# A change to a kernel

A Trainium2 kernel in raw Bass. Each change is traced through the code before it is run; then its result is given, and at the end why.

## The inputs

From the reference program:

~~~python
kernel_name = 'mk_hybrid_d2_jaxref_r8_3f3c28'
~~~

The reference program's inputs, by name, type and shape:

~~~text
L0_attn_a_x: float32 [4, 1024, 128]
L0_attn_a_W_in: float32 [128, 128]
L0_attn_a_b_in: float32 [128]
L0_attn_a_log_A: float32 [16, 8]
L0_attn_a_B_p: float32 [16, 8]
L0_attn_a_C_p: float32 [16, 8]
L0_attn_a_W_out: float32 [128, 128]
L0_attn_a_b_out: float32 [128]
L0_attn_a_gamma: float32 [128]
L0_attn_a_beta: float32 [128]
L0_attn_b_Wq: float32 [128, 128]
L0_attn_b_bq: float32 [128]
L0_attn_b_Wk: float32 [128, 128]
L0_attn_b_bk: float32 [128]
L0_attn_b_Wv: float32 [128, 128]
L0_attn_b_bv: float32 [128]
L0_ffn_gate: float32 [128, 8]
L0_ffn_experts_w1: float32 [8, 128, 512]
L0_ffn_experts_w2: float32 [8, 512, 128]
L0_ffn_experts_w3: float32 [8, 128, 512]
L1_attn_a_Wq: float32 [128, 128]
L1_attn_a_bq: float32 [128]
L1_attn_a_Wk: float32 [128, 128]
L1_attn_a_bk: float32 [128]
L1_attn_a_Wv: float32 [128, 128]
L1_attn_a_bv: float32 [128]
L1_attn_a_Wp: float32 [128, 128]
L1_attn_a_bp: float32 [128]
L1_attn_a_rel_bias_table: float32 [32, 16]
L1_attn_b_w_qkv: float32 [128, 3072]
L1_attn_b_w_out: float32 [1024, 128]
L1_attn_b_ln_g: float32 [128]
L1_attn_b_ln_b: float32 [128]
L1_attn_b_mem_beta: float32 [1, 16, 1, 1]
L1_ffn_w_router: float32 [128, 4]
L1_ffn_w_v: float32 [4, 128, 1024]
L1_ffn_w_proj: float32 [4, 512, 128]
~~~

## The kernel

This version passes the check below. Parts that the changes do not touch are left out, as marked.

~~~python
from contextlib import ExitStack
import concourse.bass as bass
from concourse import mybir
F32 = mybir.dt.float32
U32 = mybir.dt.uint32
I32 = mybir.dt.int32
ALU = mybir.AluOpType
ACT = mybir.ActivationFunctionType
AX_X = mybir.AxisListType.X
P = 128
BATCH, SEQ = 4, 1024
NT = BATCH * SEQ // P
# ... lines 13 to 19 left out
    def sb(self, name, shape, dt=F32):
        return self.ctx.enter_context(self.nc.sbuf_tensor(f"{self.prefix}_{name}", shape, dt))
    def ps(self, name, shape, dt=F32):
# ... lines 23 to 45 left out
def bl(ap, n):
    return ap.unsqueeze(2).to_broadcast([ap.shape[0], ap.shape[1], n])
# ... lines 48 to 51 left out
class Norm:
# ... lines 53 to 60 left out
    def dve_rstd(self, dve):
        dve.wait_ge(self.std_ready, 1)
        self.nc.vector.reciprocal(self.RS[:], self.std[:]).then_inc(self.rs_ready, 1)
        dve.wait_ge(self.rs_ready, 1)
    def dve_rows(self, c):
        for k in range(CT):
            n = c * CT + k
            last = self.nc.vector.tensor_scalar(self.xn[:, k, :], tile_of(self.g.X, n),
                                                tile_of(self.g.MV, n)[:, 0:1], self.RS[:, bass.ds(n, 1)],
                                                ALU.subtract, ALU.mult)
# ... lines 71 to 73 left out
        last = nc.vector.bn_stats(raw[:, k, :], tile_of(g.X, c * CT + k))
    ch.link(last)
    for k in range(CT):
        last = nc.vector.bn_aggr(g.mv4[:, k, :], raw[:, k, :])
    ch.link(last)
    return nc.vector.tensor_copy(g.MV[:, bass.ds(c * CT, CT), :], g.mv4[:])
def ssm_layer(nc, g, x, w_in_t, b_in, log_a, b_p, c_p, w_out_t, b_out, gamma, beta):
    with ExitStack() as ctx:
# ... lines 82 to 101 left out
        made, params_turned, params_ready, e_ready, setup = (s.sem(n) for n in ("made", "params_turned", "params_ready", "e_ready", "setup"))
# ... lines 103 to 110 left out
        with nc.Block() as block:
# ... lines 112 to 211 left out
            def _(pe):
# ... lines 213 to 224 left out
                def output_bias(c):
                    if c >= 2:
                        pe.wait_ge(z_ready, c - 1)
                    nc.tensor.matmul(ps_o[c % 2][:], g.ones[0:1, :], bc(brow[:], CT),
                                     start=True, stop=False, skip_group_check=True)
                def output(c):
                    pe.wait_ge(y_ready, c + 1)
                    for k in range(CT):
                        last = nc.tensor.matmul(ps_o[c % 2][:, k, :], y[:, c % 2, k * P:k * P + P], woc[:], start=False, stop=True,
                                                skip_group_check=True)
# ... lines 235 to 256 left out
            def _(dve):
# ... lines 258 to 266 left out
                def input_scale(k):
                    lo, hi = GROUPS[k][0] * CT, GROUPS[k][1] * CT
                    dve.wait_ge(std_in, k + 1)
                    nc.vector.reciprocal(RS[:, lo:hi], std[:, lo:hi]).then_inc(rs_in, 1)
                    dve.wait_ge(rs_in, k + 1)
                    nc.vector.scalar_tensor_tensor(NB[:, lo:hi], g.MV[:, lo:hi, 0], -1.0, RS[:, lo:hi], ALU.mult, ALU.mult).then_inc(nb_in, 1)
                def constants():
# ... lines 274 to 277 left out
                    nc.vector.reciprocal(cols[:, 4:5], cols[:, 7:8]).then_inc(setup, 1)
# ... lines 279 to 300 left out
                def output_scale(c):
# ... lines 302 to 304 left out
                    nc.vector.reciprocal(ro[:, c % 2, :], so[:, c % 2, :]).then_inc(ro_ready, 1)
# ... lines 306 to 351 left out
def expert_layer(nc, g, name, experts, top, weights, gate_w, up_of, down, result=None):
# ... lines 353 to 356 left out
    SLOTS = K + E - 1
# ... lines 358 to 362 left out
    with ExitStack() as ctx:
# ... lines 364 to 389 left out
        held, past_mid, tok, second, spare = (s.sb(n, [P, SLOTS]) for n in ("held", "past_mid", "tok", "second", "spare"))
# ... lines 391 to 401 left out
        ps = s.ps("ps", [P, 8, 512])
# ... lines 403 to 405 left out
        names = ("std_ready", "made", "steps_made", "later_ready", "ids_ready", "chain", "xn_ready", "xn_stored", "xn_turned", "xt_ready",
                 "gate_ready", "lg_ready", "lg_copied", "lg_turned", "hots_ready", "ranks_ready", "gap_ready", "ex_ready", "tiles_ready", "signs_ready", "halves_ready", "coded_ready", "summed", "sums_ready", "codes_ready", "experts_ready", "table_ready", "place_ready",
                 "up_copied", "x_turned", "xst_ready", "g_ready", "u_ready", "silu_ready", "hid_ready", "y_ready", "y_copied",
                 "first_added", "pool_first", "weighted", "x_ready", "x_added")
        S = {n: s.sem(n) for n in names}
# ... lines 411 to 422 left out
        with nc.Block() as block:
            @block.sync
            def _(sp):
# ... lines 426 to 435 left out
                if result is not None:
                    for c in range(NC_):
                        if pool_adds(c):
                            sp.wait_ge(S["x_ready"], c + 1 if top == 2 else c // 2 + 1)
# ... lines 440 to 444 left out
            def _(pool):
# ... lines 446 to 469 left out
                pool.sem_inc(S["made"], 1)
# ... lines 471 to 488 left out
                for c in range(NC_):
                    if pool_adds(c):
# ... lines 491 to 500 left out
                        nc.gpsimd.tensor_tensor(xc, xc, got[:, top - 1, c * CT:c * CT + CT, :], ALU.add).then_inc(S["x_ready"], 1)
            @block.scalar
            def _(act):
# ... lines 504 to 536 left out
                def up_weights(n):
                    e = nc.values_load(table_e[0:1, n:n + 1], engines=(mybir.EngineType.Activation,), min_val=0, max_val=E - 1,
                                       skip_runtime_bounds_check_because="table_e counts the experts that end before a slot and is cut at E - 1 by VectorE")
                    if n >= WS:
                        act.wait_ge(S["u_ready"], n - WS + 1)
# ... lines 542 to 560 left out
            def _(pe):
# ... lines 562 to 612 left out
                def up(n, first, bank):
                    for j in range(IB):
                        last = nc.tensor.matmul(ps[:, bank, j * P:j * P + P], up_w[:, n % WS, first + j * P:first + j * P + P], xst[:, n % 2, :], start=True, stop=True)
# ... lines 616 to 627 left out
                for n in range(SLOTS):
# ... lines 629 to 635 left out
                    up(n, CHUNK, 2 + n % 2).then_inc(S["u_ready"], 1)
# ... lines 637 to 644 left out
            def _(dve):
                ch = Chain(dve, S["chain"])
                dve.wait_ge(S["std_ready"], 1)
                ch.link(nc.vector.reciprocal(rstd[:], std[:]))
                for c in range(NC_):
                    for t in range(c * CT, c * CT + CT):
                        last = nc.vector.tensor_scalar(xn[:, t, :], g.X[:, t, :], g.MV[:, t, 0:1], rstd[:, t:t + 1], ALU.subtract, ALU.mult)
# ... lines 652 to 656 left out
                for b in range(2):
                    dve.wait_ge(S["lg_turned"], b + 1)
                    half = slice(b * (NT // 2), b * (NT // 2) + NT // 2)
                    for r in range(top):
                        here = lg[:, half] if r else ps_l[:, half]
                        if r:
                            ch.link(nc.vector.scalar_tensor_tensor(lg[:, half], hot[:, 0, half], -3.0e38, ps_l[:, half], ALU.mult, ALU.add))
                        ch.link(nc.vector.tensor_reduce(best[:, r, half], here, AX_X, ALU.max))
                        ch.link(nc.vector.tensor_tensor(is_best[:, half], here, bl(best[:, r, half], E), ALU.is_equal))
                        ch.link(nc.vector.tensor_tensor(is_best[:, half], is_best[:, half], bc(countdown[:], NT // 2), ALU.mult))
                        ch.link(nc.vector.tensor_reduce(first[:, half], is_best[:, half], AX_X, ALU.max))
                        ch.link(nc.vector.tensor_tensor(hot[:, r, half], bc(countdown[:], NT // 2), bl(first[:, half], E), ALU.is_equal))
                if top == 2:
                    nc.vector.tensor_tensor(hots[:], hot[:, 0], hot[:, 1], ALU.add).then_inc(S["hots_ready"], 1)
                    nc.vector.tensor_tensor(wsum[:], best[:, 1], best[:, 0], ALU.subtract).then_inc(S["gap_ready"], 1)
# ... lines 672 to 679 left out
                ch.link(nc.vector.tensor_scalar(tiles[:], tiles[:], HALF, None, ALU.subtract))
                ch.link(nc.vector.tensor_tensor_scan(done[:], g.ones[:, 0:E], tiles[:], 0.0, ALU.mult, ALU.add))
                nc.vector.tensor_tensor(rank[:], upto[:], ps_rank, ALU.add)
                ch.link(nc.vector.scalar_tensor_tensor(start[:], done[:], -63.5 / P, tiles[:], ALU.add, ALU.subtract))
                ch.link(nc.vector.scalar_tensor_tensor(rank[:], bl(start[:], NT), float(P), rank[:], ALU.mult, ALU.add))
# ... lines 685 to 689 left out
                ch.link(nc.vector.tensor_scalar(tile_no[:], tile_no[:], HALF, None, ALU.subtract))
# ... lines 691 to 694 left out
                for k in range(K):
                    times = code_twice if by_vector(k) else code
                    nc.vector.tensor_scalar(coded[:, k, :], slot_hf[:], tile_all[:, k:k + 1], times[:, k % NT:k % NT + 1], ALU.is_equal, ALU.mult).then_inc(S["coded_ready"], 1)
                    if by_vector(k):
                        nc.vector.tensor_scalar(signs[:, k, :], col_id[:], rows_of[:, k:k + 1], 0.5, ALU.is_lt, ALU.subtract).then_inc(S["halves_ready"], 1)
                ch.link(nc.vector.tensor_tensor(past[:], bl(slot_id[0:1, :], E), bc(done[0:1], SLOTS), ALU.is_ge))
# ... lines 701 to 711 left out
                ch.link(nc.vector.scalar_tensor_tensor(tok[:], held[:], float(MID), past_mid[:], ALU.add, ALU.add))
                nc.vector.tensor_copy(token_at[:], tok[:]).then_inc(S["table_ready"], 1)
                ch.link(nc.vector.scalar_tensor_tensor(spare[:], held[:], 0.0, spare_row[:], ALU.is_equal, ALU.mult))
                if top == 2:
                    ch.link(nc.vector.tensor_scalar(second[:], codes[:, 1], 0.0, float(TOKENS), ALU.not_equal, ALU.mult))
                    ch.link(nc.vector.tensor_tensor(tok[:], tok[:], second[:], ALU.add))
                nc.vector.tensor_tensor(result_at[:], tok[:], spare[:], ALU.add).then_inc(S["place_ready"], 1)
                if top == 2:
                    dve.wait_ge(S["ex_ready"], 1)
                    ch.link(nc.vector.tensor_scalar_add(wsum[:], ex[:], 1.0))
                    ch.link(nc.vector.reciprocal(w_all[:, 0, :], wsum[:]))
                    ch.link(nc.vector.tensor_tensor(w_all[:, 1, :], w_all[:, 0, :], ex[:], ALU.mult))
                def hidden(n):
                    dve.wait_ge(S["silu_ready"], n + 1)
                    dve.wait_ge(S["u_ready"], n + 1)
# ... lines 727 to 750 left out
                def measure(c):
                    if pool_adds(c):
                        dve.wait_ge(S["x_ready"], c + 1 if top == 2 else c // 2 + 1)
# ... lines 754 to 768 left out
def landmark_layer(nc, g, wq, bq, wk, bk, wv, bv):
# ... lines 770 to 775 left out
    with ExitStack() as ctx:
# ... lines 777 to 792 left out
        loaded, made, spread = (s.sem(n) for n in ("loaded", "made", "spread"))
# ... lines 794 to 802 left out
        with nc.Block() as block:
# ... lines 804 to 809 left out
            def _(pool):
# ... lines 811 to 819 left out
                def row(n):
# ... lines 821 to 823 left out
                    last = nc.gpsimd.tensor_scalar(xn[:, c % 4, k, :], g.X[:, n, :], g.MV[:, n, 0:1], RS[:, n:n + 1], ALU.subtract, ALU.mult)
# ... lines 825 to 864 left out
            def _(pe):
# ... lines 866 to 879 left out
                def sum_tile(n):
                    b, t = n // TB, n % TB
                    bank = ps_sum[:, b % 2, :]
# ... lines 883 to 886 left out
                    nc.tensor.matmul(bank[:, 0:P], kk[:, n % 4, :], k3[:, n % 4, :], start=(t == 0), stop=(t == TB - 1), skip_group_check=True)
                    nc.tensor.matmul(bank[0:LM, P:2 * P], avg[:, WIN - PER * t:WIN - PER * t + LM], kk[:, n % 4, :],
                                     start=False, stop=(t == TB - 1), skip_group_check=True)
# ... lines 890 to 943 left out
            def _(dve):
                dve.wait_ge(std_ready, 1)
                nc.vector.reciprocal(RS[:], std[:]).then_inc(rstd_ready, 1)
                dve.wait_ge(rstd_ready, 1)
                for c in range(AHEAD):
                    for k in range(CT):
                        n = c * CT + k
                        last = nc.vector.tensor_scalar(xn[:, c, k, :], g.X[:, n, :], g.MV[:, n, 0:1], RS[:, n:n + 1], ALU.subtract, ALU.mult)
# ... lines 952 to 963 left out
                def weigh(n):
                    dve.wait_ge(exp_ready, n + 1)
                    nc.vector.reciprocal(rs[:, n, :], sums[:, n, :]).then_inc(rs_ready, 1)
# ... lines 967 to 1017 left out
def causal_layer(nc, g, wq, bq, wk, bk, wv, bv, wp, bp, table, wq_sw, bq_sw, wk_sw, bk_sw, rope, onehot):
    H, D = 16, 8
    TB = SEQ // P
    NP = 3
    KD = NP * NP * D
# ... lines 1023 to 1025 left out
    U = BATCH * NG
    SCALE = 1.0 / D ** 0.5
# ... lines 1028 to 1046 left out
    def halves_of(b):
        return [slice(0, CHUNK), slice(CHUNK, SEQ)] if b == 0 else [slice(0, SEQ)]
# ... lines 1049 to 1052 left out
    def walk(turn_x=idle, project=idle, split=idle, values=idle, turn_bias=idle, stack=idle, top=idle, join=idle, lower=idle,
# ... lines 1054 to 1088 left out
        for u in range(U):
            b, gr = u // NG, u % NG
            for bi in range(NB):
# ... lines 1092 to 1117 left out
                if b + 1 < BATCH:
# ... lines 1119 to 1133 left out
        turn_y(BATCH - 1, n + 1)
        out(BATCH - 1, n + 2)
    with ExitStack() as ctx:
# ... lines 1137 to 1153 left out
        vp = s.sb("vp", [P, 2, TB, H, D + 1])
# ... lines 1155 to 1167 left out
        ps = s.ps("ps", [P, 8, 512])
        dram_bias = nc.dram_tensor("scratch_bias", (H, 384), F32).ap()
        dram_toeplitz = nc.dram_tensor("scratch_toeplitz", (H, P, W2), F32).ap()
        dram_pieces = [nc.dram_tensor("scratch_q_piece", (2, NP, D, H, SEQ), BF).ap(), nc.dram_tensor("scratch_k_piece", (2, D, NP, H, SEQ), BF).ap()]
# ... lines 1172 to 1200 left out
        with nc.Block() as block:
            @block.sync
            def _(sp):
# ... lines 1204 to 1223 left out
                def stack(u):
# ... lines 1225 to 1229 left out
                    heads = slice(gr * G4, gr * G4 + G4)
                    q_rows = dram_pieces[0][b % 2].rearrange("a d h t -> (a d) h t")[:, heads]
                    k_rows = dram_pieces[1][b % 2].rearrange("d c h t -> (d c) h t")[:, heads]
                    sp.dma_start(stacks[0:KD, u % 3, 0], q_rows.unsqueeze(1).to_broadcast([NP * D, NP, G4, SEQ])).then_inc(stacks_loaded[u % 3], 16)
                    for a in range(NP):
                        sp.dma_start(stacks[a * NP * D:(a + 1) * NP * D, u % 3, 1], k_rows).then_inc(stacks_loaded[u % 3], 16)
# ... lines 1236 to 1248 left out
            def _(pool):
# ... lines 1250 to 1257 left out
                nc.gpsimd.memset(vp[:, :, :, :, D:D + 1], 1.0).then_inc(filled, 1)
# ... lines 1259 to 1262 left out
                def split(b, side):
# ... lines 1264 to 1273 left out
                    nc.gpsimd.tensor_tensor(full[:], full[:], piece[:, 0, :], ALU.subtract).then_inc(rest1, 1)
# ... lines 1275 to 1277 left out
                    nc.gpsimd.tensor_tensor(piece[:, 2, :], full[:], piece[:, 1, :], ALU.subtract).then_inc(piece3, 1)
                for b in range(BATCH):
                    if b:
                        pool.wait_ge(xt_ready, b)
                        for k in range(TB):
                            t = b * TB + k
                            last = nc.gpsimd.tensor_scalar(xn[:, k, :], g.X[:, t, :], g.MV[:, t, 0:1], norm_rs[:, t:t + 1], ALU.subtract, ALU.mult)
# ... lines 1285 to 1292 left out
            def _(act):
                nc.scalar.activation(norm_std[:], g.MV[:, :, 1], ACT.Sqrt, bias=g.eps[:, 0:1]).then_inc(std_ready, 1)
                def turn_bias(gr, n):
                    heads = slice(gr * G4 // 2, gr * G4 // 2 + G4 // 2)
# ... lines 1297 to 1319 left out
                def values(b, n):
                    act.wait_ge(slot_filled, n + 1)
                    nc.scalar.activation(vp[:, b % 2, :, :, 0:D], slot(n).rearrange("p a (t h d) -> p (a t) h d", t=CT, d=D), ACT.Copy).then_inc(vp_ready, 1)
# ... lines 1323 to 1351 left out
            def _(pe):
# ... lines 1353 to 1409 left out
                def scores(u, bi, j0):
# ... lines 1411 to 1419 left out
                    for j in range(j0, j0 + 2):
# ... lines 1421 to 1423 left out
                        last = nc.tensor.matmul(ps[:, tile_bank(i), lo - c0:hi - c0], stacks[:, u % 3, 1, j, kt * P:kt * P + P], stacks[:, u % 3, 0, j, lo:hi],
                                                start=True, stop=(lo == mid or by_vector(bi, j)), skip_group_check=True)
                        if lo < mid and not by_vector(bi, j):
                            for k in range(NP):
                                last = nc.tensor.matmul(ps[:, tile_bank(i), lo - c0:mid - c0], ident_bf[:], bias_kp[:, k, (u % NG * G4 + j) // 2, lo - kt * P:mid - kt * P],
                                                        start=False, stop=(k == NP - 1), skip_group_check=True)
                        last.then_inc(st_ready, 1)
                def products(u, bi):
# ... lines 1432 to 1440 left out
                    for j in range(G4):
                        i = u * NS + bi * G4 + j
                        pe.wait_ge(p_ready, i + 1)
                        nc.tensor.matmul(ps[32 * j:32 * j + D + 1, 7, lo - c0:hi - c0], vp[:, b % 2, kt, gr * G4 + j, :], pt[:, i % 8, lo - c0:hi - c0],
                                         start=(kt == 0), stop=(kt == 4 * q4 + 3), skip_group_check=True).then_inc(pv_done, 1)
# ... lines 1446 to 1468 left out
            def _(dve):
# ... lines 1470 to 1472 left out
                nc.vector.reciprocal(norm_rs[:], norm_std[:]).then_inc(rs_ready, 1)
                dve.wait_ge(rs_ready, 1)
                def turn_x(b, n):
                    if b == 0:
                        for t in range(TB):
                            last = nc.vector.tensor_scalar(xn[:, t, :], g.X[:, t, :], g.MV[:, t, 0:1], norm_rs[:, t:t + 1], ALU.subtract, ALU.mult)
# ... lines 1479 to 1506 left out
                def split(b, side, part):
                    if b:
                        return
                    for h, cols in enumerate(halves_of(b)):
                        if part == 1:
                            dve.wait_ge(piece1, pieces_made(b, side, h))
                            nc.vector.tensor_tensor(full[:, cols], full[:, cols], piece[:, 0, cols], ALU.subtract).then_inc(rest1, 1)
                        if part == 3:
                            dve.wait_ge(piece2, pieces_made(b, side, h))
                            dve.wait_ge(rest1, pieces_made(b, side, h))
                            nc.vector.tensor_tensor(piece[:, 2, cols], full[:, cols], piece[:, 1, cols], ALU.subtract).then_inc(piece3, 1)
# ... lines 1518 to 1521 left out
                def turn_bias(gr, n):
                    heads = slice(gr * G4 // 2, gr * G4 // 2 + G4 // 2)
                    turned = slot_row(n).rearrange("p (h r w) -> p r h w", r=2, w=W2)
                    dve.wait_ge(bias_copied, 2 * gr + 2)
                    nc.vector.tensor_tensor(bias_rest[:, gr], turned[:, 0], bias_kp[:, 0, heads], ALU.subtract).then_inc(bias_rest1, 1)
# ... lines 1527 to 1529 left out
                    nc.vector.tensor_tensor(bias_kp[:, 2, heads], bias_rest[:, gr], bias_kp[:, 1, heads], ALU.subtract).then_inc(bias_split, 1)
# ... lines 1531 to 1560 left out
                def lower(u, n):
# ... lines 1562 to 1566 left out
                    ch.mark(nc.vector.scalar_tensor_tensor(m_rest[:], turned, -1.0, m_piece[:, 0, :], ALU.mult, ALU.subtract))
# ... lines 1568 to 1570 left out
                    nc.vector.tensor_tensor(m_piece[:, 2, :], m_rest[:], m_piece[:, 1, :], ALU.subtract).then_inc(mp_ready, 1)
                def gather_y(u, n):
# ... lines 1573 to 1577 left out
                    ch.link(nc.vector.reciprocal(yrs[:], turned[:, :, :, D]))
                    nc.vector.tensor_tensor(yy[:, :, gr * G4 * D:gr * G4 * D + G4 * D].rearrange("p t (j d) -> p t j d", d=D),
                                            turned[:, :, :, 0:D], yrs[:].unsqueeze(3).to_broadcast([P, TB, G4, D]), ALU.mult).then_inc(yy_ready, 1)
                    dve.wait_ge(yy_ready, u + 1)
                    dve.sem_inc(slot_free[n % 2], 1)
                def out(b, n):
                    dve.wait_ge(slot_filled, n + 1)
                    dve.wait_ge(x_biased, b + 1)
                    xb = g.X[:, b * TB:b * TB + TB, :]
                    nc.vector.tensor_tensor(xb, slot_row(n).rearrange("p (t d) -> p t d", t=TB), xb, ALU.add).then_inc(x_added, 1)
                    dve.wait_ge(x_added, b + 1)
                    dve.sem_inc(slot_free[n % 2], 1)
                    if b == BATCH - 1:
                        for k in range(TB + 1):
                            row_stats(b, k)
                def row_stats(b, k):
                    if k < TB:
                        nc.vector.bn_stats(raw[:, k, :], g.X[:, b * TB + k, :]).then_inc(stats_made, 1)
                    if 1 <= k <= TB:
                        dve.wait_ge(stats_made, b * TB + k)
                        nc.vector.bn_aggr(g.MV[:, b * TB + k - 1, :], raw[:, k - 1, :])
                walk(turn_x=turn_x, project=project, split=split, top=top, values=values, turn_bias=turn_bias, join=join, lower=lower, scores=scores, gather_y=gather_y, out=out, row_stats=row_stats)
        s.clear()
def memory_layer(nc, g, wq, wk, wv, w_out, ln_g, ln_b, mem_beta, rope):
    H, D, SEG = 16, 64, 32
    W = SEQ // SEG
    QH = 4
    NQ = H // QH
# ... lines 1606 to 1612 stand in the diff
    GROUP = 4 * NQ
    with ExitStack() as ctx:
        s = Scope(nc, ctx, "im")
        norm = Norm(nc, g, s)
        w2 = s.sb("w2", [P, 2, H // 2, P])
        wv_s = s.sb("wv", [P, H * D])
        wo = s.sb("wo", [P, H // 2, P])
        lncol = s.sb("lncol", [P, 2])
        cs = s.sb("cs", [P, 2, SEG])
        mask = s.sb("mask", [P, PB, SEG])
        gate = s.sb("gate", [P, 3, H])
        xn = s.sb("xn2", [P, 2, CT, P])
        XT = s.sb("xt_all", [P, W, BATCH * SEG])
        ee, rr, below = s.sb("ee", [P, 4 * P]), s.sb("rr", [P, 4 * P]), s.sb("below", [P, 4 * P])
        t1, t2, mates = s.sb("t1", [P, 4 * P]), s.sb("t2", [P, 2, 4 * P]), s.sb("mates", [P, 2, 4 * P])
# ... lines 1628 to 1633 stand in the diff
        s1 = s.sb("s1", [P, QH, SEG])
        pe_, pn, pt = s.sb("pe_", [P, QH, SEG]), s.sb("pn", [P, QH, SEG]), s.sb("pt", [P, QH, SEG])
        pt_e = s.sb("pt_e", [P, 2, QH, BATCH, SEG])
        own, share, own_g = s.sb("own", [P, BATCH, SEG]), s.sb("share", [P, H]), s.sb("own_g", [P, NQ, QH, BATCH, SEG])
        nm, sm, rs = s.sb("nm", [P, QH]), s.sb("sm", [P, 2, QH]), s.sb("rs", [P, QH])
        m1 = s.sb("m1", [P, 2, QH, D])
        oT = s.sb("ot", [P, 2, H // 2, BATCH, 4, SEG])
        raw = s.sb("raw", [P, BATCH, 6])
        ps = s.ps("ps", [P, 8, 512])
        b_qk, b_lift = ps[:, 2, :], ps[:, 3, :]
        b_up = ps[:, UP:UP + BATCH, 0:PB * E1]
        b_ot = ps[:, UP:UP + PB, OT:OT + P]
        b_out = ps[:, UP + 2:UP + 4, OT:OT + 2 * P].rearrange("p c (d f) -> p c d f", f=P)
# ... lines 1647 to 1655 stand in the diff
            return ap.rearrange("p (e k) d -> p e k d", e=2)
        def over(ap, n):
# ... lines 1658 to 1664 stand in the diff
        parts = [(i, PB * q) for i in range(W // 4) for q in range(NQ)]
        products, added_in, stats_in = {}, {}, {}
        for p, (i, first) in enumerate(parts):
            for b in range(BATCH):
                slot = GROUP * (i + 1) + 4 + (2 * first + b) // (1 if i < W // 4 - 2 else 2)
                if i == W // 4 - 1:
                    slot = N + 1 + first // PB
                products.setdefault(slot, []).append((p, b))
            added_in[slot + 1] = p
            if p % NQ == NQ - 1 and i < W // 4 - 1:
                for b in range(BATCH):
                    stats_in[slot + 2 + b] = (i, b)
        adds_by = [sum(at <= k for at in added_in) for k in range(N + 7)]
        def idle(*_):
            pass
        with nc.Block() as block:
            @block.sync
            def _(sp):
                sp.dma_start(lncol[:, 0:1], ln_g.rearrange("(p a) -> p a", a=1)).then_inc(S["rows_loaded"], 16)
                sp.dma_start(lncol[:, 1:2], ln_b.rearrange("(p a) -> p a", a=1)).then_inc(S["rows_loaded"], 16)
                sp.dma_start(gate[:, 0, :], mem_beta.rearrange("a h b c -> (a h b c)").partition_broadcast(P)).then_inc(S["gate_loaded"], 16)
                for i, m in enumerate((wq, wk)):
                    sp.dma_start(w2[:, i], m.rearrange("d (n f) -> d n f", f=P)).then_inc(S["loaded"], 16)
                sp.dma_start(cs[:], rope).then_inc(S["loaded"], 16)
                sp.dma_start(wv_s[:], wv).then_inc(S["loaded"], 16)
                sp.dma_start(wo[:], w_out.rearrange("(n f) d -> f n d", f=P)).then_inc(S["loaded"], 16)
                for k in range(N):
                    sp.wait_ge(S["t2_ready"], k + 1)
                    if k >= 2:
# ... lines 1694 to 1699 stand in the diff
                for b in range(BATCH):
                    pool.wait_ge(S["made"], b + 1)
                    nc.gpsimd.affine_select(out=mask[32 * b:32 * b + 32], in_=mask[32 * b:32 * b + 32], compare_op=ALU.is_ge, fill=-1.0e30,
                                            base=0, pattern=[[0, PB], [-1, SEG]], channel_multiplier=1).then_inc(S["made"], 1)
                pool.wait_ge(S["made"], 5)
                nc.gpsimd.memset(mem[:], 0.0).then_inc(S["made"], 1)
                pool.wait_ge(S["made"], 6)
                nc.gpsimd.memset(mem[:, :, :, :, D:E1], 1.0e-6).then_inc(S["made"], 1)
                pool.wait_ge(S["made"], 7)
                nc.gpsimd.memset(uu[:, :, :, D:E1], -1.0).then_inc(S["made"], 1)
                pool.wait_ge(S["made"], 8)
                nc.gpsimd.memset(own[:], 0.0).then_inc(S["made"], 1)
                for b in range(BATCH):
# ... lines 1713 to 1718 stand in the diff
                        shape = [P, PB, BATCH, SEG]
                        gated = nc.gpsimd.tensor_tensor(own_g[:, q, e * PB:e * PB + PB], own[:].unsqueeze(1).to_broadcast(shape),
                                                        share[:, q * QH + e:q * QH + QH:2].unsqueeze(2).unsqueeze(3).to_broadcast(shape), ALU.mult)
                gated.then_inc(S["own_gated"], 1)
                pool.wait_ge(S["own_gated"], 1)
                def spread(j):
                    pool.wait_ge(S["pt_ready"], j + 1)
                    if j >= 2:
                        pool.wait_ge(S["weighed"], j - 1)
                    shape = [P, QH, BATCH, SEG]
                    nc.gpsimd.tensor_tensor(pt_e[:, j % 2], pt[:].unsqueeze(2).to_broadcast(shape), own_g[:, j % NQ], ALU.mult).then_inc(S["pte_ready"], 1)
# ... lines 1730 to 1737 stand in the diff
                    pool.wait_ge(S["ab_used"], k + 1)
                    pool.wait_ge(mates_ready[k % 2], 32 * (k // 2 + 1))
                    nc.gpsimd.tensor_tensor(rope_qk[:, k % 2].rearrange("p a b -> p (a b)"), t1[:], mates[:, k % 2, :], ALU.subtract).then_inc(S["rope_ready"], 1)
                def features(k):
                    pool.wait_ge(S["below_exp"], k + 1)
                    if k >= 3:
                        pool.wait_ge(S["recalled"], k - 2)
                    nc.gpsimd.tensor_tensor(el[:, k % 3].rearrange("p a b -> p (a b)"), ee[:], rr[:], ALU.add).then_inc(S["el_ready"], 1)
                for k in range(N + 3):
                    if k < N:
                        features(k)
                    if 0 <= k - 3 < N:
                        spread(k - 3)
                    if 0 <= k - 3 < LEARNED:
                        surprise(k - 3)
                    if k < N:
                        rotate(k)
            @block.scalar
            def _(act):
                norm.act_std(act)
                act.wait_ge(S["rows_loaded"], 32)
                for c in range(2 * BATCH):
                    b, h = c // 2, c % 2
                    act.wait_ge(S["turned"], c + 1)
                    nc.scalar.activation(XT[:, h * 16:h * 16 + 16, b * SEG:b * SEG + SEG], ps[:, 2 + c % 2, :].rearrange("p (w t) -> p w t", t=SEG), ACT.Identity,
                                         scale=lncol[:, 0:1], bias=lncol[:, 1:2]).then_inc(S["xt_ready"], 1)
                act.wait_ge(S["gate_loaded"], 16)
                nc.scalar.activation(gate[:, 1, :], gate[:, 0, :], ACT.Exp, scale=-1.0)
                nc.scalar.activation(gate[:, 2, :], gate[:, 0, :], ACT.Exp).then_inc(S["g_ready"], 1)
                def copy_out(j):
                    act.wait_ge(S["weighed"], j + 1)
                    w, q = j // NQ, j % NQ
                    if j >= 2 * GROUP and j % GROUP == 0:
                        act.wait_ge(S["out_ready"], 4 * NQ * (j // GROUP - 1))
                    nc.scalar.activation(oT[:, w // 4 % 2, q * PB:q * PB + PB, :, w % 4, :], b_ot.rearrange("p n (b t) -> p n b t", t=SEG), ACT.Copy).then_inc(S["ot_copied"], 1)
# ... lines 1773 to 1780 left out
                def recall(j):
# ... lines 1782 to 1784 left out
                    for h in range(QH):
                        last = nc.scalar.activation(pe_[:, h, :], s1[:, h, :], ACT.Exp, bias=nm[:, h:h + 1], accum_out=sm[:, j % 2, h:h + 1])
                    last.then_inc(S["p_ready"], 1)
                def lift_out(k):
                    act.wait_ge(S["lift_ready"], k + 1)
                    if k >= NQ:
                        act.wait_ge(S["weighed"], k - NQ + 1)
                    nc.scalar.activation(lift[:, k % NQ].rearrange("p a b -> p (a b)"), b_lift, ACT.Copy).then_inc(S["lifted"], 1)
                for k in range(-1, N + 5):
                    if 0 <= k - 4 < N:
                        copy_out(k - 4)
                    if 0 <= k < N:
                        lift_out(k)
                    if k + 1 < N:
                        features(k + 1)
                    if 0 <= k - 2 < N:
                        recall(k - 2)
            @block.tensor
            def _(pe):
                def for_heads(fn):
                    for blk in range(PB):
                        for b in range(BATCH):
# ... lines 1807 to 1812 stand in the diff
                    if j:
                        pe.wait_ge(S["m1_ready"], j)
                    for_heads(lambda half, bank, blk, b, tok: nc.tensor.matmul(ps[tok, bank, SC + blk * SEG:SC + blk * SEG + SEG], rope_qk[half, r, blk, tok], rope_qk[half, r, PB + blk, tok],
                                                                               start=True, stop=True, skip_group_check=True)).then_inc(S["scored"], 1)
                def weigh(j):
                    pe.wait_ge(S["m1_ready"], j + 1)
                    if LEARNED:
                        pe.wait_ge(S["mem_ready"], min(j + 1, LEARNED))
                    if j:
                        pe.wait_ge(S["ot_copied"], j)
                    pe.wait_ge(S["pte_ready"], j + 1)
                    for n in range(PB):
                        nc.tensor.matmul(ps[:, UP + n, OT:OT + P], m1[:, j % 2, 2 * n:2 * n + 2, :].rearrange("p h d -> p (h d)"), g.ident[:], start=True, stop=False, skip_group_check=True)
                    for n in range(PB):
                        for e in range(2):
                            last = nc.tensor.matmul(ps[D * e:D * e + D, UP + n, OT:OT + P], values_of(j)[:, 2 * n + e, :], pt_e[:, j % 2, PB * e + n].rearrange("p b t -> p (b t)"),
                                                    start=False, stop=True, skip_group_check=True)
                    last.then_inc(S["weighed"], 1)
# ... lines 1831 to 1843 stand in the diff
                        pe.wait_ge(S["lifted"], k)
                    nc.tensor.matmul(b_lift[:, 0:QH * D], XT[:, k // NQ, :], wv_s[:, q * QH * D:(q + 1) * QH * D], start=True, stop=True)
                def project(k):
                    q = k % NQ
                    if k:
                        pe.wait_ge(S["ab_used"], k)
                        pe.wait_ge(S["er_ready"], k)
                    x = XT[:, k // NQ, :]
                    for i in range(2):
                        for n in range(PB):
                            c = (i * PB + n) * P
                            last = nc.tensor.matmul(b_qk[:, c:c + P], w2[:, i, q * PB + n, :], x, start=True, stop=True)
                    last.then_inc(S["proj_ready"], 1)
                def product(k, p, b):
                    i, first = parts[p]
                    pe.wait_ge(S["ot_copied"], GROUP * i + 3 * NQ + first // PB + 1)
                    pe.wait_ge(S["mem_ready"], min(k - 3, LEARNED))
                    if p:
                        pe.wait_ge(S["x_ready"], p)
                    for f in range(first, first + PB):
                        last = nc.tensor.matmul(b_out[:, b // 2, b % 2, :], oT[:, i % 2, f, b].rearrange("p s t -> p (s t)"), wo[:, f, :], start=(f == first), stop=(f == first + PB - 1))
                    last.then_inc(S["out_ready"], 1)
                def learn(j):
                    r = j % 2
                    pe.wait_ge(S["u_ready"], j + 1)
                    pe.wait_ge(S["lifted"], j + 1)
                    if j:
                        pe.wait_ge(S["mem_ready"], j)
                        pe.wait_ge(S["ot_copied"], j)
                    if adds_by[j + 3]:
                        pe.wait_ge(S["x_ready"], adds_by[j + 3])
                    keys = lift[:, j % NQ, 1].rearrange("p (n f) -> p n f", f=P)
                    for blk in range(PB):
                        for parity in range(2):
# ... lines 1878 to 1884 stand in the diff
                    pe.wait_ge(S["el_ready"], k + 1)
# ... lines 1886 to 1892 stand in the diff
                        pe.wait_ge(S["xt_ready"], c - 1)
                    for n in range(CT):
                        last = nc.tensor.transpose(ps[:, 2 + c % 2, n * P:n * P + P], xn[:, c % 2, n, :], g.ident[:])
                    last.then_inc(S["turned"], 1)
                pe.wait_ge(S["xt_ready"], 2 * BATCH)
                pe.wait_ge(S["loaded"], 80)
                for k in range(-1, N + 5):
                    if 0 <= k - 2 < N:
                        score(k - 2)
                        prev(k - 2)
                    if 0 <= k < N:
                        lift_values(k)
                    if 0 <= k - 4 < N:
                        weigh(k - 4)
                    if 0 <= k - 2 < N:
                        num(k - 2)
                    if 0 <= k < N:
                        lift_keys(k)
                    if k + 1 < N:
                        project(k + 1)
                    for p, b in products.get(k, ()):
                        product(k, p, b)
                    if 0 <= k - 3 < LEARNED:
                        learn(k - 3)
            @block.vector
            def _(dve):
                norm.dve_rstd(dve)
                for c in range(2 * BATCH):
                    if c >= 2:
                        dve.wait_ge(S["turned"], c - 1)
                    for n in range(CT):
                        t = c * CT + n
# ... lines 1925 to 1931 stand in the diff
                dve.wait_ge(S["loaded"], 80)
                seg = lambda ap: ap.rearrange("p (n t) -> p n t", t=SEG)
                tab = lambda i: bc(cs[:, i, :], 4 * P // SEG)
                def remember(j):
                    dve.wait_ge(S["upd_ready"], j + 1)
                    m = mem[:, j % NQ].rearrange("p b k e -> p b (k e)")
                    nc.vector.tensor_tensor(m, m, b_up, ALU.subtract).then_inc(S["mem_ready"], 1)
                def sines(k):
                    dve.wait_ge(S["er_ready"], k + 1)
                    if k >= 2:
                        dve.wait_ge(mates_ready[k % 2], 32 * (k // 2))
                    nc.vector.tensor_tensor(seg(t2[:, k % 2, :]), seg(b_qk), tab(1), ALU.mult).then_inc(S["t2_ready"], 1)
                def cosines(k):
                    if k:
                        dve.wait_ge(S["rope_ready"], k)
                    nc.vector.tensor_tensor(seg(t1[:]), seg(b_qk), tab(0), ALU.mult).then_inc(S["ab_used"], 1)
                def shares(j):
                    dve.wait_ge(S["p_ready"], j + 1)
                    nc.vector.reciprocal(rs[:], sm[:, j % 2]).then_inc(S["rsum_ready"], 1)
                def scale_p(j):
                    dve.wait_ge(S["rsum_ready"], j + 1)
                    nc.vector.tensor_tensor(pn[:], pe_[:], bl(rs[:], SEG), ALU.mult).then_inc(S["pn_ready"], 1)
                def turn_p(j):
                    dve.wait_ge(S["pn_ready"], j + 1)
                    if j:
                        dve.wait_ge(S["pte_ready"], j)
                    nc.vector.transpose(pt[:].rearrange("p a b -> p (a b)"), pn[:].rearrange("p a b -> p (a b)")).then_inc(S["pt_ready"], 1)
                def recall(j):
                    q, r = j % NQ, j % 2
# ... lines 1961 to 1981 stand in the diff
                    if p:
                        dve.wait_ge(S["x_ready"], p)
                    rows = g.X[:, tile:NT:SEQ // P, :].rearrange("p (c d) f -> p c d f", c=2)
                    nc.vector.tensor_tensor(rows, rows, b_out, ALU.add).then_inc(S["x_ready"], 1)
                def row_stats(i, b):
                    dve.wait_ge(S["x_ready"], NQ * (i + 1))
                    nc.vector.bn_stats(raw[:, b, :], g.X[:, i + b * (SEQ // P), :]).then_inc(S["stats"], 1)
                def row_sums(i, b):
                    dve.wait_ge(S["stats"], BATCH * i + b + 1)
                    nc.vector.bn_aggr(g.MV[:, i + b * (SEQ // P), :], raw[:, b, :])
                for k in range(N + 6):
                    if 0 <= k - 4 < LEARNED:
                        remember(k - 4)
                    if k < N:
                        sines(k)
                    if k < N:
                        cosines(k)
                    if 0 <= k - 3 < N:
                        shares(k - 3)
                    if 0 <= k - 3 < N:
                        scale_p(k - 3)
# ... lines 2003 to 2009 left out
                    if 0 <= k - 2 < N:
                        recall(k - 2)
                for b in range(BATCH):
                    row_stats(W // 4 - 1, b)
                for b in range(BATCH):
# ... lines 2015 to 2018 left out
def build(nc, a, out):
    with ExitStack() as ctx:
# ... lines 2021 to 2027 left out
        E0, E1 = a["L0_ffn_gate"].shape[1], a["L1_ffn_w_router"].shape[1]
# ... lines 2029 to 2031 left out
        gate = s0.sb("gate", [P, E0])
        g.weights_loaded = s.sem("weights_loaded")
        def load_weights(sp):
            for dst, src in ((gate[:], a["L0_ffn_gate"]), (w13[:, :, 0:512], a["L0_ffn_experts_w1"].rearrange("e h i -> h e i")),
# ... lines 2036 to 2040 left out
        def place_later_weights():
            s1 = Scope(nc, later_weights, "w1")
            wv, wp, router = (s1.sb(n, sh) for n, sh in (("wv", [P, E1, 1024]), ("wproj", [P, E1, 4, P]), ("router", [P, E1])))
# ... lines 2044 to 2050 left out
        def l0_experts(name):
            expert_layer(nc, g, name, E0, 2, 16 * 4, gate, lambda e: tile_of(w13, e), lambda e, j: tile_of(w2[:, :, j, :], e))
        def l1_experts(name, result=None):
            wv, wp, router = later["wv"], later["wp"], later["router"]
            expert_layer(nc, g, name, E1, 1, 16 * 7, router, lambda e: tile_of(wv, e), lambda e, j: tile_of(wp[:, :, j, :], e), result)
# ... lines 2056 to 2071 left out
def shape_constants():
    import math
    import numpy as np
    T, D = 1024, 8
    inv = (1.0 / 10000.0 ** (np.arange(0, D, 2, dtype=np.float32) / D)).astype(np.float32)
# ... lines 2077 to 2124 left out
~~~

## The check

Each version is built for the chip and then run in the instruction-level simulator with its race detector on. The run must end, and the outputs must be finite and agree with the reference within bounds. A version can fail by a data race, a semaphore race, a deadlock, NaN or inf, wrong values, a read of memory that it has not written, or a refusal by the build. The simulator fills memory that was never written with NaN and refuses most reads of bytes that still belong to an earlier tile. The race detector takes semaphore waits and drains, with what follows from them, as order. Queue order serves between TensorE's matmuls and transposes, except in the row-tile case below; on another engine it does not order a compute instruction's write after an earlier compute instruction's read, whatever the distance. It also counts as data races, when nothing orders them, two engines on one PSUM bank and 32-partition quadrant, reads included; two matmuls from different row tiles of one tiling mode into one bank and quadrant; and two Pool instructions in which different Q7 cores both read or both write the same 16 partitions, the cores being counted from each operand's start partition. A wait on an engine's compute instruction covers its earlier compute instructions. Most reads of SBUF or PSUM bytes last written under another tensor's name are refused, padding included.

## Change 1, to the kernel above

~~~diff
--- before.py
+++ after.py
@@ -1606,7 +1606,7 @@
     PB = QH // 2
     SCALE = D ** -0.5
     E1 = D + 1
-    PR, NU, SC = 0, PB * E1, 2 * PB * E1
+    SC = 2 * PB * E1
     UP, OT = 4, 192
     N = W * NQ
     LEARNED = N - NQ
@@ -1628,6 +1628,7 @@
         rope_qk = s.sb("rope_qk", [P, 2, 2 * PB, P])
         el = s.sb("el", [P, 3, 2 * PB, P])
         mem = s.sb("mem", [P, NQ, BATCH, PB, E1])
+        mem_by = s.sb("mem_by", [P, NQ, 2, BATCH, PB, E1])
         lift = s.sb("lift", [P, NQ, 2, QH * D])
         uu = s.sb("uu", [P, 2, QH, E1])
         rd, dn = s.sb("rd", [P, QH]), s.sb("dn", [P, QH])
@@ -1647,9 +1648,10 @@
         names = ("rows_loaded", "gate_loaded", "loaded", "made", "g_ready", "setup", "xn_ready", "turned", "xt_ready", "proj_ready", "t2_ready", "mates_even", "mates_odd",
                  "ab_used", "below_ready", "er_ready", "below_exp", "el_ready", "rope_ready", "lift_ready", "lifted", "scored", "recalled", "s1_ready", "rd_ready", "nm_ready",
                  "known", "u_ready", "den_ready", "dn_ready", "m1_ready", "p_ready", "share_ready", "own_gated", "rsum_ready", "pn_ready", "pt_ready", "pte_ready",
-                 "upd_ready", "mem_ready", "weighed", "ot_copied", "out_ready", "x_ready", "stats")
+                 "upd_ready", "mem_ready", "placed_even", "placed_odd", "weighed", "ot_copied", "out_ready", "x_ready", "stats")
         S = {n: s.sem(n) for n in names}
         mates_ready = (S["mates_even"], S["mates_odd"])
+        placed = (S["placed_even"], S["placed_odd"])
         def both_banks(first, width):
             return ps[:, 0:2, first:first + width]
         def pairs(ap):
@@ -1658,7 +1660,7 @@
             return ap.rearrange("p (e k) -> p e k", e=2).unsqueeze(3).to_broadcast([P, 2, PB, n])
         def sorted_heads(ap):
             return ap.rearrange("p (k e) d -> p e k d", e=2)
-        prev_view, num_view = (both_banks(c, PB * E1).rearrange("p e (k d) -> p e k d", k=PB) for c in (PR, NU))
+        prev_view, num_view = (ps[:, bank, 0:QH * E1].rearrange("p (h d) -> p h d", d=E1) for bank in range(2))
         score_view = both_banks(SC, PB * SEG)
         def values_of(j):
             return lift[:, j % NQ, 0].rearrange("p (h d) -> p h d", h=QH)
@@ -1694,6 +1696,12 @@
                         sp.wait_ge(S["rope_ready"], k - 1)
                     for odd in range(2):
                         sp.dma_start(mates[1 - odd:P:2, k % 2, :], t2[odd:P:2, k % 2, :]).then_inc(mates_ready[k % 2], 16)
+                    if 0 <= k - 4 < N - NQ:
+                        j = k - 4
+                        sp.wait_ge(S["mem_ready"], j + 1)
+                        for e in range(2):
+                            half = slice(D * e, D * e + D)
+                            sp.dma_start(mem_by[half, j % NQ, e], mem[half, j % NQ]).then_inc(placed[j % 2], 16)
             @block.gpsimd
             def _(pool):
                 nc.gpsimd.memset(mask[:], 0.0).then_inc(S["made"], 1)
@@ -1713,6 +1721,11 @@
                     pool.wait_ge(S["made"], 9 + b)
                     nc.gpsimd.memset(own[SEG * b:SEG * b + SEG, b, :], 1.0).then_inc(S["made"], 1)
                 pool.wait_ge(S["made"], 13)
+                nc.gpsimd.memset(mem_by[:], 0.0).then_inc(S["made"], 1)
+                pool.wait_ge(S["made"], 14)
+                for e in range(2):
+                    nc.gpsimd.memset(mem_by[D * e:D * e + D, :, e, :, :, D:E1], 1.0e-6).then_inc(S["made"], 1)
+                pool.wait_ge(S["made"], 16)
                 pool.wait_ge(S["share_ready"], 1)
                 for q in range(NQ):
                     for e in range(2):
@@ -1730,8 +1743,8 @@
                 def surprise(j):
                     pool.wait_ge(S["known"], j + 1)
                     pool.wait_ge(S["lifted"], j + 1)
-                    new = pairs(uu[:, j % 2, :, 0:D])
-                    nc.gpsimd.tensor_tensor(new, new, sorted_heads(values_of(j)), ALU.subtract).then_inc(S["u_ready"], 1)
+                    new = uu[:, j % 2, :, 0:D]
+                    nc.gpsimd.tensor_tensor(new, new, values_of(j), ALU.subtract).then_inc(S["u_ready"], 1)
                 def rotate(k):
                     if k >= 2:
                         pool.wait_ge(S["scored"], k - 1)
@@ -1807,6 +1820,11 @@
                             for parity in range(2):
                                 last = fn(slice(D * parity, D * parity + D), parity, blk, b, slice(SEG * b, SEG * b + SEG))
                     return last
+                def for_pairs(fn):
+                    for blk in range(PB):
+                        for b in range(BATCH):
+                            last = fn(blk, b, slice(SEG * b, SEG * b + SEG))
+                    return last
                 def score(j):
                     r = j % 2
                     pe.wait_ge(S["rope_ready"], j + 1)
@@ -1831,13 +1849,13 @@
                 def prev(j):
                     q, r = j % NQ, j % 3
                     if j >= NQ:
-                        pe.wait_ge(S["mem_ready"], j - NQ + 1)
-                    for_heads(lambda half, bank, blk, b, tok: nc.tensor.matmul(ps[tok, bank, PR + blk * E1:PR + blk * E1 + E1], el[half, r, PB + blk, tok], mem[half, q, b, blk, :],
-                                                                               start=True, stop=True, skip_group_check=True))
+                        pe.wait_ge(placed[j % 2], 32 * ((j - NQ) // 2 + 1))
+                    for_pairs(lambda blk, b, tok: nc.tensor.matmul(ps[tok, 0, blk * 2 * E1:blk * 2 * E1 + 2 * E1], el[:, r, PB + blk, tok], mem_by[:, q, :, b, blk, :],
+                                                                   start=True, stop=True, skip_group_check=True))
                 def num(j):
                     q, r = j % NQ, j % 3
-                    for_heads(lambda half, bank, blk, b, tok: nc.tensor.matmul(ps[tok, bank, NU + blk * E1:NU + blk * E1 + E1], el[half, r, blk, tok], mem[half, q, b, blk, :],
-                                                                               start=True, stop=True, skip_group_check=True)).then_inc(S["recalled"], 1)
+                    for_pairs(lambda blk, b, tok: nc.tensor.matmul(ps[tok, 1, blk * 2 * E1:blk * 2 * E1 + 2 * E1], el[:, r, blk, tok], mem_by[:, q, :, b, blk, :],
+                                                                   start=True, stop=True, skip_group_check=True)).then_inc(S["recalled"], 1)
                 def lift_values(k):
                     q = k % NQ
                     if k:
@@ -1878,7 +1896,7 @@
                             half = slice(D * parity, D * parity + D)
                             for b in range(BATCH):
                                 tok = slice(SEG * b, SEG * b + SEG)
-                                last = nc.tensor.matmul(b_up[half, b, blk * E1:blk * E1 + E1], keys[tok, blk, half], uu[tok, r, PB * parity + blk, :],
+                                last = nc.tensor.matmul(b_up[half, b, blk * E1:blk * E1 + E1], keys[tok, blk, half], uu[tok, r, 2 * blk + parity, :],
                                                         start=True, stop=True, skip_group_check=True)
                     last.then_inc(S["upd_ready"], 1)
                 def lift_keys(k):
@@ -1886,7 +1904,7 @@
                     for n in range(PB):
                         last = nc.tensor.transpose(b_lift[:, QH * D + n * P:QH * D + n * P + P], el[:, k % 3, PB + n, :], g.ident[:])
                     last.then_inc(S["lift_ready"], 1)
-                pe.wait_ge(S["made"], 13)
+                pe.wait_ge(S["made"], 16)
                 for c in range(2 * BATCH):
                     pe.wait_ge(S["xn_ready"], c + 1)
                     if c >= 2:
@@ -1925,7 +1943,7 @@
                         last = nc.vector.tensor_scalar(xn[:, c % 2, n, :], g.X[:, t, :], g.MV[:, t, 0:1], norm.RS[:, t:t + 1], ALU.subtract, ALU.mult)
                     last.then_inc(S["xn_ready"], 1)
                 dve.wait_ge(S["g_ready"], 1)
-                dve.wait_ge(S["made"], 13)
+                dve.wait_ge(S["made"], 16)
                 nc.vector.tensor_scalar_add(gate[:, 1:3, :], gate[:, 1:3, :], 1.0).then_inc(S["setup"], 1)
                 dve.wait_ge(S["setup"], 1)
                 nc.vector.reciprocal(share[:], gate[:, 2, :]).then_inc(S["share_ready"], 1)
@@ -1961,21 +1979,20 @@
                     dve.wait_ge(S["recalled"], j + 1)
                     nc.vector.scalar_tensor_tensor(s1[:].rearrange("p (e k) t -> p e (k t)", e=2), score_view, SCALE, bc(mask[:].rearrange("p k t -> p (k t)"), 2),
                                                    ALU.mult, ALU.add).then_inc(S["s1_ready"], 1)
-                    nc.vector.reciprocal(rd[:].rearrange("p (e k) -> p e k", e=2), prev_view[:, :, :, D]).then_inc(S["rd_ready"], 1)
+                    nc.vector.reciprocal(rd[:], prev_view[:, :, D]).then_inc(S["rd_ready"], 1)
                     dve.wait_ge(S["s1_ready"], j + 1)
                     nc.vector.tensor_reduce(nm[:], s1[:], AX_X, ALU.max, negate=True).then_inc(S["nm_ready"], 1)
                     dve.wait_ge(S["rd_ready"], j + 1)
-                    nc.vector.scalar_tensor_tensor(dn[:].rearrange("p (e k) -> p e k", e=2), num_view[:, :, :, D], 1.0e-6,
-                                                   gate[:, 1, q * QH:q * QH + QH].rearrange("p (k e) -> p e k", e=2), ALU.add, ALU.mult).then_inc(S["den_ready"], 1)
+                    nc.vector.scalar_tensor_tensor(dn[:], num_view[:, :, D], 1.0e-6, gate[:, 1, q * QH:q * QH + QH], ALU.add, ALU.mult).then_inc(S["den_ready"], 1)
                     if 2 <= j < LEARNED:
                         dve.wait_ge(S["upd_ready"], j - 1)
-                    nc.vector.tensor_tensor(pairs(uu[:, r, :, 0:D]), prev_view[:, :, :, 0:D], over(rd[:], D), ALU.mult).then_inc(S["known"], 1)
+                    nc.vector.tensor_tensor(uu[:, r, :, 0:D], prev_view[:, :, 0:D], bl(rd[:], D), ALU.mult).then_inc(S["known"], 1)
                     dve.wait_ge(S["den_ready"], j + 1)
                     nc.vector.reciprocal(dn[:], dn[:]).then_inc(S["dn_ready"], 1)
                     dve.wait_ge(S["dn_ready"], j + 1)
                     if j >= 2:
                         dve.wait_ge(S["weighed"], j - 1)
-                    nc.vector.tensor_tensor(sorted_heads(m1[:, r]), num_view[:, :, :, 0:D], over(dn[:], D), ALU.mult).then_inc(S["m1_ready"], 1)
+                    nc.vector.tensor_tensor(m1[:, r], num_view[:, :, 0:D], bl(dn[:], D), ALU.mult).then_inc(S["m1_ready"], 1)
                 def add(p):
                     tile = parts[p][0]
                     dve.wait_ge(S["out_ready"], BATCH * (p + 1))
~~~

### Trace

1. The hunks in order.
 - PR and NU go; SC stays 2*2*65 = 260.
 - New SBUF `mem_by` [128, 4, 2, 4, 2, 65].
 - New semaphores `placed_even` and `placed_odd`.
 - `prev_view` is bank 0 cols 0:260 and `num_view` is bank 1 cols 0:260, heads in natural order.
 - The sync queue gains two DMAs per j from `mem` to `mem_by`, incrementing `placed[j % 2]`.
 - Pool zeroes `mem_by` and seeds its last column; `made` ends at 16.
 - `surprise` uses natural head order.
 - `for_pairs`, `prev` and `num` use K=128 matmuls on `mem_by`; `prev` waits on `placed`.
 - `learn` indexes `uu` by `2 * blk + parity`.
 - PE and DVE wait for `made` 16.
 - DVE `recall` reads the new views.

2. Constants: W=32, QH=4, NQ=4, PB=2, D=64, E1=65, N=128, LEARNED=124. Does a product overrun its bank or the scores? `blk*2*E1` gives columns 0..129 and 130..259. Scores hold 260..323 of both banks, and a bank holds 512 floats. Nothing overlaps.

3. Is the arithmetic the same? `el[:, r, PB + blk, tok]` contracts both heads of a pair over 128 rows. Columns e*65+d of `mem_by[:, q, :, b, blk, :]` are nonzero only in rows 64e..64e+63, because the DMA writes `mem_by[half, j % NQ, e]` and the memset zeroes the rest. Output column block e is therefore head 2*blk+e, which matches `"p (h d)"`. Gate, `dn`, `m1`, `values_of(j)` and `uu` all use h = 2*blk+e, and `learn` takes `2 * blk + parity`. Scores keep their (e k) order and their own view. The values agree.

4. Initialisation: `made` counts 13, then 14 for the zero fill, then one for each 1.0e-6 memset, giving 16. Those two memsets write partitions 0-63 and 64-127, so no two Q7 cores write the same partitions, and both follow the wait for 14. PE and DVE wait for 16, and Pool waits for 16 before `share_ready`; no cycle arises. `mem_by` is written under its own name before prev(0). The initial 1e-6 matches `mem`.

5. Operands: the output slice has 130 columns and the moving operand has 2 runs of 65, 520 floats apart, also 130 elements. A run pattern of this kind is within one instruction's dims. The printed lines show no builder rule on equal rank. `start=True, stop=True` on each matmul accumulates nothing, so cleared bits beside finished scores cost nothing.

6. PE tiles and bank sharing: scores use 64-row tiles with parity 0 in bank 0 and parity 1 in bank 1. The new products use all 128 rows and differ only in column tile, so they are not two row tiles of one mode. DVE reads banks 0 and 1 after `recalled` j+1. PE writes them again after `m1_ready` j, the last of DVE's reads for that j. The bank handoff is ordered.

7. Space: `mem_by` costs 4*2*4*2*65*4 = 16,640 bytes. Other tensors that are live here are in omitted lines, so the total cannot be formed.

8. Data order of the copy: the DMA for j waits `mem_ready` j+1, which follows learn(j), itself after num(j) on PE. The old readers of slot j%4 are done. remember(j+4) overwrites `mem` only after learn(j+4), which follows prev(j+4)'s wait on `placed`. The same wait precedes the later DMA for j+4 into that slot. All of this leans on the `placed` wait meaning what it says.

9. Counts: prev(4) waits `placed[0]` ≥ 32, prev(5) waits `placed[1]` ≥ 32, prev(6) waits `placed[0]` ≥ 64. prev(127) waits `placed[1]` ≥ 32*(123//2+1) = 1984, which j = 1, 3, .., 123 supply (62 times 32). The arithmetic is right.

10. Can increments of another DMA meet prev(4)'s wait for 32? DMAs for j=0 and j=2 share `placed[0]`. The j=0 pair is issued at sync k=4, the j=2 pair at sync k=6. Is the latter issued only after prev(4) has passed its wait? At k=6 sync waits `t2_ready` 7, `rope_ready` 5 and `mem_ready` 3.
 - `mem_ready` 3 comes from remember(2), needing `upd_ready` 3 from learn(2), which PE issues at the tail of its iteration 5. prev(4) is in PE iteration 6, later.
 - `rope_ready` 5 is rotate(4), needing `scored` 3, from score(2) in PE iteration 4.
 - `t2_ready` 7 is sines(6), DVE iteration 6. Before it stands recall(3), needing `recalled` 4, from num(3) in PE iteration 5. `er_ready` 7 rests on project(6), also PE iteration 5.
 
 Nothing in these chains reaches prev(4).

11. Does another wait order the completion of the j=0 copy? `placed` is waited on only in `prev`; prev(5) waits on the other semaphore. The mates DMAs signal `mates_ready`, and the Trainium skill's page "DMA: Bandwidth & Descriptors" says that two DMAs through the same engine are not ordered and that completion is not FIFO per issuing engine. Part of ACT `features` is omitted, but its position in the ACT loop, before recall(4), matches project(6). The visible PE stage that feeds it precedes prev(4).

12. Consequence: with j=0's copies still partly in flight, j=2's copies may add to `placed[0]` and bring it to 32. The Trainium skill's page "DMA: Bandwidth & Descriptors" warns of exactly this case of two DMAs in flight on one semaphore. `mates_ready` avoids it, since `rope_ready` k-1 shows that rotate(k-2) has passed its wait before DMA k issues. Reuse of `placed` has no equivalent; alternation by parity keeps j and j+1 apart but not j and j+2. The pattern repeats at j=1 against 3, and on to 121 against 123.

13. Deadlock: sync at k needs `mem_ready` k-3, given by remember(k-4) at the start of DVE iteration k, which precedes the sines(k) sync has already awaited. No cycle there.

14. Weighing: layout, head order, seeding and bank handoff hold. The fault found is the shared `placed` semaphore, present by program order on every schedule even if timing usually hides it. The forecast is a report that the wait in `prev` can be met by increments of a different copy. A space refusal or a data-race label for the same unordered pair remains a lesser possibility.

Verdict before the run: it fails with a semaphore race (chance of passing: 15 in 100).

### Result

The version failed with a semaphore race.

~~~text
SemaphoreRace: SP (I-29919) increments semaphore 144:im_placed_even from 32 to 48 and is not ordered after PE (I-35014)'s wait for it >= 32, which can be met by SP (I-29905) (incremented it to 16), SP (I-29906) (incremented it to 32) and also by SP (I-29906) (incremented it to 32) and this update: on hardware the wait may pass after either.
~~~

## Trying a fix

Steps 10 to 12 found it: I-29905 and I-29906 are the j=0 copies, I-29919 the first j=2 copy (32 to 48), and I-35014 the wait of `prev(4)`. A repair needs one semaphore per slot, because only copy j+4 is issued after the wait for copy j.

~~~diff
--- before.py
+++ after.py
@@ -1649,8 +1649,8 @@
                  "ab_used", "below_ready", "er_ready", "below_exp", "el_ready", "rope_ready", "lift_ready", "lifted", "scored", "recalled", "s1_ready", "rd_ready", "nm_ready",
                  "known", "u_ready", "den_ready", "dn_ready", "m1_ready", "p_ready", "share_ready", "own_gated", "rsum_ready", "pn_ready", "pt_ready", "pte_ready",
-                 "upd_ready", "mem_ready", "placed_even", "placed_odd", "weighed", "ot_copied", "out_ready", "x_ready", "stats")
+                 "upd_ready", "mem_ready", "placed_0", "placed_1", "placed_2", "placed_3", "weighed", "ot_copied", "out_ready", "x_ready", "stats")
         S = {n: s.sem(n) for n in names}
         mates_ready = (S["mates_even"], S["mates_odd"])
-        placed = (S["placed_even"], S["placed_odd"])
+        placed = tuple(S[f"placed_{q}"] for q in range(NQ))
         def both_banks(first, width):
             return ps[:, 0:2, first:first + width]
@@ -1702,5 +1702,5 @@
                         for e in range(2):
                             half = slice(D * e, D * e + D)
-                            sp.dma_start(mem_by[half, j % NQ, e], mem[half, j % NQ]).then_inc(placed[j % 2], 16)
+                            sp.dma_start(mem_by[half, j % NQ, e], mem[half, j % NQ]).then_inc(placed[j % NQ], 16)
             @block.gpsimd
             def _(pool):
@@ -1850,5 +1850,5 @@
                     q, r = j % NQ, j % 3
                     if j >= NQ:
-                        pe.wait_ge(placed[j % 2], 32 * ((j - NQ) // 2 + 1))
+                        pe.wait_ge(placed[j % NQ], 32 * (j // NQ))
                     for_pairs(lambda blk, b, tok: nc.tensor.matmul(ps[tok, 0, blk * 2 * E1:blk * 2 * E1 + 2 * E1], el[:, r, PB + blk, tok], mem_by[:, q, :, b, blk, :],
                                                                    start=True, stop=True, skip_group_check=True))
~~~

Copy j+4 waits for `mem_ready` j+5, hence for `learn(j+4)`, which follows the wait in `prev(j+4)`; no uncounted increment can meet that wait. `prev(4)` to `prev(7)` need 32, `prev(127)` needs 992, which 31 pairs supply. Two more semaphores are taken, with number 144 well below 256. No wait is added, so no new cycle arises. The remaining risk is a second fault that the first report hid. Chance of passing: 88 in 100.

The patched version passed the check.

The race report is gone with no wait added, so the patch cures the fault; it gives up two more semaphores. It was not run on a chip. "only copy j+4 is issued after the wait for copy j" is false: copy j+3 needs `learn(j+3)`, which follows `prev(j+4)` in TensorE iteration j+6. So "needs one semaphore per slot" is also too strong: by this order three would do, though no run tested that.

## Why change 1 failed

Where a wait counts the increments of DMAs in flight, an increment that it did not count is safe only when ordered after the wait or after the increments that it counted. Before the change, `prev` waited on `mem_ready`, which `remember` raises by one per VectorE instruction, so no DMA increment took part in that wait.

A chip is exposed too. The Trainium skill's page "DMA: Bandwidth & Descriptors" reports stale reads on trn2 from such sharing; `prev` could read an old `mem_by` slot.

The trace in hindsight. The forecast was right. Step 10 decided it, tracing SP's three waits at k = 6 and finding none that reaches `prev(4)`; step 12 drew the consequence. Step 7 left the space total open; the failing version was built and simulated, and the patched version keeps `mem_by`, so space is settled. Step 5's doubt about operand rank is settled, and step 13's finding of no deadlock is borne out, by the patched version. Step 11 rested partly on left-out lines of ACT `features`; the message bears out its conclusion.

To carry over. When a change signals DMA copies on semaphores chosen by `j % 2`, check that the waits before the copy j + 2 reach back to the consumer's wait for copy j or to the completion of copy j; if only the waits before a later copy reach back to either, two semaphores are too few.
